# Start-up of the fused attention and FFN kernel: PE warm-up, load order, and the first K projection

A Trainium2 kernel in raw Bass, reviewed for correctness before it was run.

## The reference

~~~python
import numpy as np
import jax
import jax.numpy as jnp
def _softmax(x, axis=-1):
    return jax.nn.softmax(x, axis=axis)
def _gelu(x):
    return jax.nn.gelu(x, approximate=True)
def _silu(x):
    return jax.nn.silu(x)
def _sigmoid(x):
    return jax.nn.sigmoid(x)
def _layernorm(x, axis=-1, eps=1e-05):
    m = jnp.mean(x, axis=axis, keepdims=True)
    v = jnp.var(x, axis=axis, keepdims=True)
    return (x - m) / jnp.sqrt(v + eps)
def _scatter_add(tgt, idx, src, axis=0):
    return tgt.at[idx].add(src)
def _segment_sum(src, seg, n):
    return jax.ops.segment_sum(src, seg, n)
kernel_name = 'mk_seq_postln_d1_jaxref_r8_93a8d7'
def setup_inputs(seed: int=0):
    np.random.seed(seed)
    _w = jnp.asarray
    def _L0_attn_setup():
        import jax, jax.numpy as jnp
        import numpy as np
        H = 32
        G = 8
        D = 128
        HID = 512
        THETA = 10000.0
        def _rope(x, pos):
            half = D // 2
            inv_freq = 1.0 / THETA ** (jnp.arange(0, half, dtype=jnp.float32) / half)
            ang = pos[:, None].astype(jnp.float32) * inv_freq[None, :]
            cos = jnp.cos(ang)[None, None]
            sin = jnp.sin(ang)[None, None]
            x1, x2 = (x[..., :half], x[..., half:])
            return jnp.concatenate([x1 * cos - x2 * sin, x1 * sin + x2 * cos], axis=-1)
        key = jax.random.key(seed)
        ks = jax.random.split(key, 9)
        s = 0.02
        return {'hidden_states': jax.random.normal(ks[0], (1, 256, HID), jnp.float32), 'Wq': jax.random.normal(ks[1], (HID, H * D), jnp.float32) * s, 'bq': jnp.zeros((H * D,), jnp.float32), 'Wk': jax.random.normal(ks[2], (HID, G * D), jnp.float32) * s, 'bk': jnp.zeros((G * D,), jnp.float32), 'Wv': jax.random.normal(ks[3], (HID, G * D), jnp.float32) * s, 'bv': jnp.zeros((G * D,), jnp.float32), 'Wo': jax.random.normal(ks[4], (H * D, HID), jnp.float32) * s, 'bo': jnp.zeros((HID,), jnp.float32)}
    _L0_attn_in = _L0_attn_setup()
    def _L0_ffn_setup():
        import jax, jax.numpy as jnp
        import numpy as np
        SCALING = 16.0 / 8.0
        GAMMA = 1.0
        EPS = 1e-12
        key = jax.random.key(seed)
        ks = jax.random.split(key, 8)
        B, T, H, O = (4, 256, 512, 512)
        E_tot, E_act, r = (16, 4, 8)
        return {'x': jax.random.normal(ks[0], (B, T, H), jnp.float32), 'W_base': jax.random.normal(ks[1], (O, H), jnp.float32) * 0.02, 'b_base': jax.random.normal(ks[2], (O,), jnp.float32) * 0.02, 'lora_A': jax.random.normal(ks[3], (E_tot, r, H), jnp.float32) * 0.02, 'lora_B': jax.random.normal(ks[4], (E_tot, O, r), jnp.float32) * 0.02, 'router_W': jax.random.normal(ks[5], (E_tot, H), jnp.float32) * 0.02, 'router_b': jax.random.normal(ks[6], (E_tot,), jnp.float32) * 0.02, 'domain_prior': jax.random.uniform(ks[7], (E_tot,), jnp.float32), 'active': jnp.arange(E_act, dtype=jnp.int32)}
    _L0_ffn_in = _L0_ffn_setup()
    _d = {'L0_attn_hidden_states': _L0_attn_in['hidden_states'], 'L0_attn_Wq': _L0_attn_in['Wq'], 'L0_attn_bq': _L0_attn_in['bq'], 'L0_attn_Wk': _L0_attn_in['Wk'], 'L0_attn_bk': _L0_attn_in['bk'], 'L0_attn_Wv': _L0_attn_in['Wv'], 'L0_attn_bv': _L0_attn_in['bv'], 'L0_attn_Wo': _L0_attn_in['Wo'], 'L0_attn_bo': _L0_attn_in['bo'], 'L0_ffn_W_base': _L0_ffn_in['W_base'], 'L0_ffn_b_base': _L0_ffn_in['b_base'], 'L0_ffn_lora_A': _L0_ffn_in['lora_A'], 'L0_ffn_lora_B': _L0_ffn_in['lora_B'], 'L0_ffn_router_W': _L0_ffn_in['router_W'], 'L0_ffn_router_b': _L0_ffn_in['router_b'], 'L0_ffn_domain_prior': _L0_ffn_in['domain_prior'], 'L0_ffn_active': _L0_ffn_in['active']}
    _x0 = _d['L0_attn_hidden_states']
    _d['L0_attn_hidden_states'] = jax.random.normal(jax.random.fold_in(jax.random.key(seed), 1), (2, 512, 512), dtype=_x0.dtype)
    del _x0
    return _d
def reference(L0_attn_hidden_states, L0_attn_Wq, L0_attn_bq, L0_attn_Wk, L0_attn_bk, L0_attn_Wv, L0_attn_bv, L0_attn_Wo, L0_attn_bo, L0_ffn_W_base, L0_ffn_b_base, L0_ffn_lora_A, L0_ffn_lora_B, L0_ffn_router_W, L0_ffn_router_b, L0_ffn_domain_prior, L0_ffn_active):
    def _L0_attn_ref(hidden_states, Wq, bq, Wk, bk, Wv, bv, Wo, bo):
        import jax, jax.numpy as jnp
        import numpy as np
        H = 32
        G = 8
        D = 128
        HID = 512
        THETA = 10000.0
        def _rope(x, pos):
            half = D // 2
            inv_freq = 1.0 / THETA ** (jnp.arange(0, half, dtype=jnp.float32) / half)
            ang = pos[:, None].astype(jnp.float32) * inv_freq[None, :]
            cos = jnp.cos(ang)[None, None]
            sin = jnp.sin(ang)[None, None]
            x1, x2 = (x[..., :half], x[..., half:])
            return jnp.concatenate([x1 * cos - x2 * sin, x1 * sin + x2 * cos], axis=-1)
        B, S, _ = hidden_states.shape
        R = H // G
        q = hidden_states @ Wq + bq
        k = hidden_states @ Wk + bk
        v = hidden_states @ Wv + bv
        q = q.reshape(B, S, H, D).transpose(0, 2, 1, 3)
        k = k.reshape(B, S, G, D).transpose(0, 2, 1, 3)
        v = v.reshape(B, S, G, D).transpose(0, 2, 1, 3)
        pos = jnp.arange(S)
        q = _rope(q, pos)
        k = _rope(k, pos)
        qg = q.reshape(B, G, R, S, D)
        scores = jnp.einsum('bgrsd,bgtd->bgrst', qg, k) / jnp.sqrt(jnp.float32(D))
        causal = jnp.tril(jnp.ones((S, S), dtype=bool))
        scores = jnp.where(causal[None, None, None], scores, jnp.finfo(scores.dtype).min)
        probs = jax.nn.softmax(scores, axis=-1)
        ctx = jnp.einsum('bgrst,bgtd->bgrsd', probs, v)
        ctx = ctx.reshape(B, H, S, D).transpose(0, 2, 1, 3).reshape(B, S, H * D)
        return ctx @ Wo + bo
    def _L0_ffn_ref(x, W_base, b_base, lora_A, lora_B, router_W, router_b, domain_prior, active):
        import jax, jax.numpy as jnp
        import numpy as np
        SCALING = 16.0 / 8.0
        GAMMA = 1.0
        EPS = 1e-12
        y = jnp.einsum('bth,oh->bto', x, W_base) + b_base
        A = lora_A[active]
        Bm = lora_B[active]
        z = jnp.einsum('bth,erh->bter', x, A)
        contribs = jnp.einsum('bter,eor->bteo', z, Bm) * SCALING
        logits = jnp.einsum('bth,eh->bte', x, router_W) + router_b
        logits = logits[..., active]
        prior = domain_prior[active]
        alpha = jax.nn.softmax(jnp.log(prior + EPS) + logits / GAMMA, axis=-1)
        return y + jnp.einsum('bteo,bte->bto', contribs, alpha)
    x = L0_attn_hidden_states
    x = _layernorm(x + _L0_attn_ref(x, L0_attn_Wq, L0_attn_bq, L0_attn_Wk, L0_attn_bk, L0_attn_Wv, L0_attn_bv, L0_attn_Wo, L0_attn_bo), axis=-1)
    x = _layernorm(x + _L0_ffn_ref(x, L0_ffn_W_base, L0_ffn_b_base, L0_ffn_lora_A, L0_ffn_lora_B, L0_ffn_router_W, L0_ffn_router_b, L0_ffn_domain_prior, L0_ffn_active), axis=-1)
    return x
_drawn_inputs = setup_inputs
def setup_inputs(seed=0):
    import zlib
    import numpy as np
    out = dict(_drawn_inputs(seed))
    spreads = {'L0_attn_bq': (0.0, 0.8),
     'L0_attn_bk': (0.0, 0.8),
     'L0_attn_bv': (0.0, 0.1),
     'L0_attn_bo': (0.0, 0.1)}
    factors = {'L0_attn_Wq': 4.724,
     'L0_attn_Wk': 4.62,
     'L0_ffn_b_base': 3.238,
     'L0_ffn_router_W': 6.693,
     'L0_ffn_router_b': 200.0,
     'L0_ffn_domain_prior': 200.0}
    for name, (base, spread) in spreads.items():
        noise = np.random.default_rng([zlib.crc32(name.encode()), seed]).standard_normal(out[name].shape)
        drawn = base * np.exp(spread * noise) if base else spread * noise
        out[name] = jnp.asarray(drawn.astype(out[name].dtype))
    for name, factor in factors.items():
        out[name] = (out[name] * factor).astype(out[name].dtype)
    return out
~~~

## The kernel before

This version passed the check below.

Parts that the change does not touch are left out, as marked.

~~~python
import concourse.bass as bass
from concourse import mybir
from contextlib import ExitStack
F32 = mybir.dt.float32
F32R = mybir.dt.float32r
I32 = mybir.dt.int32
ALU = mybir.AluOpType
ACT = mybir.ActivationFunctionType
P = 128
B, S, HID = 2, 512, 512
H, G, D = 32, 8, 128
R = H // G
KT = HID // P
TT = S // P
NT = B * TT
STEPS = B * R
E, RANK = 16, 8
ER = E * RANK
WARM_UP = 8
ARW = 256
SCALE = float(D) ** -0.5
LORA_SCALING = 16.0 / 8.0
LN_EPS = 1e-05
PRIOR_EPS = 1e-12
BIG = 3.0e38
OFF = -1.0e37
SCOL = [0, 128, 384, 768, 1280]
PT_T1, PT_T0, PT_T2, PT_END = 0, 384, 896, 1152
PROJ_Q = [0, 2, 3, 5, 6, 8, 9, 11]
PROJ_KV = {0: 1, 2: 4, 4: 7, 6: 10}
PROJ_PER = 12
ROPES_UP_TO = [1, 2, 3, 4, 4, 5, 6, 7, 8, 9, 9, 10]
ROPE_Q = [0, 2, 3, 4, 5, 7, 8, 9]
ROPE_K = {0: 1, 4: 6}
ROPE_PER = 10
TR_P = [0, 3, 6, 9, 13, 16, 19, 22]
TR_V = {3: 12, 7: 25}
TR_PER = 26
SC_PER = 3
TR_ALL = 1 + TR_PER * (G - 1) + 25
PREP_A, PREP_RT, PREP_LB, N_PREP = 4, 5, 6, 7
LATE_Z = NT
def kv_shift(g, n):
    return 1 if isinstance(g, int) and g < 0 and n == 4 else 0
def q_shift(g, n):
    return -1 if isinstance(g, int) and g == G - 1 and n == 5 else 0
def proj_q(g, n):
    return 4 + PROJ_PER * g + PROJ_Q[n] + q_shift(g, n)
def bank_q(g, n):
    return (PROJ_Q[n] + q_shift(g, n)) % 2
def bank_kv(g, n):
    return (PROJ_KV[n] + kv_shift(g, n)) % 2
def ropes_before(g, j):
# ... lines 54 to 60 left out
N_FIRST = 3
def rope_slot(j):
    return (3 + j) % 2
PROJ_ALL = proj_q(G - 1, 5) + 1
ROPE_ALL = rope_q(G - 1, 5) + 1
def tr_no(g, j):
    return 1 + TR_PER * g + j
def layer_program(nc, x, wq, bq, wk, bk, wv, bv, wo, bo, w_base, b_base, lora_a, lora_b,
# ... lines 69 to 71 left out
    wq_v = wq.rearrange("(k p) n -> p k n", p=P)
    wk_v = wk.rearrange("(k p) n -> p k n", p=P)
    wv_v = wv.rearrange("(k p) n -> p k n", p=P)
    wo_v = wo.rearrange("(h d) n -> d h n", d=D)
    ctx = ExitStack()
    with ctx:
        def sb(name, shape, dt=F32):
            return ctx.enter_context(nc.sbuf_tensor(name, shape, dt))
        def ps(name):
            return ctx.enter_context(nc.psum_tensor(name, [P, 512], F32))
        def sem(name):
            return ctx.enter_context(nc.semaphore(name))
        xT_hi = sb("xT_hi", [P, KT, B * S], F32R)
        xT_lo = sb("xT_lo", [P, KT, B * S], F32R)
        acc = sb("acc", [P, NT, HID])
        wq_raw = sb("wq_raw", [P, KT, R * D])
        wk_raw = sb("wk_raw", [P, KT, D])
        wv_raw = sb("wv_raw", [P, KT, D])
        wo_raw = sb("wo_raw", [P, R, HID])
        wq_hi = sb("wq_hi", [P, R, KT, D], F32R)
        wq_lo = sb("wq_lo", [P, R, KT, D], F32R)
        wkv_hi = sb("wkv_hi", [P, 2, KT, D], F32R)
        wkv_lo = sb("wkv_lo", [P, 2, KT, D], F32R)
        wo_hi = sb("wo_hi", [P, R, HID], F32R)
        wo_lo = sb("wo_lo", [P, R, HID], F32R)
# ... lines 97 to 104 left out
        vT = sb("vT", [P, S])
        prob = sb("prob", [P, 2, SCOL[4]])
        pT_3 = sb("pT_3", [P, P])
        v_3 = sb("v_3", [P, B, D])
# ... lines 109 to 123 left out
        ids_sb = sb("ids_sb", [P, E])
        act_i = sb("act_i", [P, 4], I32)
        act_f = sb("act_f", [P, 4])
        cnt = sb("cnt", [P, 5, E])
        prior_sb = sb("prior_sb", [P, E])
        rb_sb = sb("rb_sb", [P, E])
        logit_c = sb("logit_c", [P, 4, E])
        neg_half = sb("neg_half", [P, TT])
        ln1_stats = sb("ln1_stats", [P, TT, 6])
        ln1_mv = sb("ln1_mv", [P, TT, 2])
        ln1_tmp = sb("ln1_tmp", [P, 6, TT])
        lnst = sb("lnst", [P, 2, 16])
        sms = sb("sms", [P, 3, TT])
        wb_raw, la_raw, lb_raw = wq_raw, wk_raw, wv_raw
        wbT_hi = wq_hi[:].rearrange("p r k d -> p r (k d)")
        wbT_lo = wq_lo[:].rearrange("p r k d -> p r (k d)")
        ar_hi = wkv_hi[:].rearrange("p a k d -> p (a k d)").rearrange("p (k c) -> p k c", c=ARW)
        ar_lo = wkv_lo[:].rearrange("p a k d -> p (a k d)").rearrange("p (k c) -> p k c", c=ARW)
        lbT_hi, lbT_lo = k_hi[:, 0, :], k_lo[:, 0, :]
        lb_jer = vT
        rt_raw = wo_raw[0:E, 0, :]
        warm = prob[:, 0, 0:P]
        zz = rope_rot
        zT_hi, zT_lo = q_hi, q_lo
        sm = rope_cos[:, 0, 0:4 * TT * E].rearrange("p (s t e) -> p s t e", s=4, t=TT)
        ps_proj = [ps("ps_proj0"), ps("ps_proj1")]
        ps_sc = [ps("ps_sc0"), ps("ps_sc1")]
        ps_tr = [ps("ps_tr0"), ps("ps_tr1")]
        ps_ctx = ps("ps_ctx")
        ps_out = ps("ps_out")
        ps_x = [*ps_tr, *ps_sc, ps_ctx, ps_out, ps_ctx, ps_out]
        ps_y = [ps_sc[0], ps_sc[1], ps_out, ps_ctx]
        x_in = [sem(f"x_in{i}") for i in range(TT)] + [sem("x_in_b1")]
        x_tr, x_hi_d, x_lo_d = sem("x_tr"), sem("x_hi_d"), sem("x_lo_d")
        ident_in, bias_in, rope_in, mask_in = sem("ident_in"), sem("bias_in"), sem("rope_in"), sem("mask_in")
        bo_in, prior_in, small_in = sem("bo_in"), sem("prior_in"), sem("small_in")
        wq_in, wk_in, wv_in, wo_in = [sem("wq_in0"), sem("wq_in1")], sem("wk_in"), sem("wv_in"), sem("wo_in")
        wb_in, la_in, lb_in, rt_in, bb_in = sem("wb_in"), sem("la_in"), sem("lb_in"), sem("rt_in"), sem("bb_in")
        out_done = sem("out_done")
        bias_tr, bias_done, acc_init = sem("bias_tr"), sem("bias_done"), sem("acc_init")
        const_done, warm_ready = sem("const_done"), sem("warm_ready")
        wq_hi_d, wq_lo_d = sem("wq_hi_d"), sem("wq_lo_d")
        wk_hi_d, wk_lo_d = sem("wk_hi_d"), sem("wk_lo_d")
        wv_hi_d, wv_lo_d = sem("wv_hi_d"), sem("wv_lo_d")
        wo_hi_d, wo_lo_d = sem("wo_hi_d"), sem("wo_lo_d")
        proj_done, evac_done = sem("proj_done"), sem("evac_done")
        cos_done, sin_done, rope_done = sem("cos_done"), sem("sin_done"), sem("rope_done")
        qk_hi_d, qk_lo_d = sem("qk_hi_d"), sem("qk_lo_d")
        sc_done, max_done, exp_done = sem("sc_done"), sem("max_done"), sem("exp_done")
        rinv_done, p_ready = sem("rinv_done"), sem("p_ready")
        tr_done, tr_hi_d, tr_lo_d = sem("tr_done"), sem("tr_hi_d"), sem("tr_lo_d")
        pv_done, ctx_hi_d, ctx_lo_d = sem("pv_done"), sem("ctx_hi_d"), sem("ctx_lo_d")
        wo_done, acc_done = sem("wo_done"), sem("acc_done")
        dve_chain, ln_done = sem("dve_chain"), sem("ln_done")
        stats_done, pool_chain, ve_done, rstd_done, x1b_done = sem("stats_done"), sem("pool_chain"), sem("ve_done"), sem("rstd_done"), sem("x1b_done")
        lb_sorted, pad_done, ln_prior, prior_eps = sem("lb_sorted"), sem("pad_done"), sem("ln_prior"), sem("prior_eps")
        z_done, nmx_done, e_done, zz_done = sem("z_done"), sem("nmx_done"), sem("e_done"), sem("zz_done")
        y_done, y_added, h2_done = sem("y_done"), sem("y_added"), sem("h2_done")
        prep_done, prep_hi_d, prep_lo_d = sem("prep_done"), sem("prep_hi_d"), sem("prep_lo_d")
        late_done, late_hi_d, late_lo_d = sem("late_done"), sem("late_hi_d"), sem("late_lo_d")
        def wait(eng, s, value):
            if isinstance(value, int) and value <= 0:
                return
            eng.wait_ge(s, value)
        def has(g):
            if not isinstance(g, int):
                return True, True, True
            return 1 <= g <= G, 0 <= g < G, g < G - 1
        def first(g):
            return isinstance(g, int) and g < 0
        def three(out_ap, w_hi, w_lo, m_hi, m_lo, first, last):
            nc.tensor.matmul(out_ap, w_hi, m_hi, start=first, stop=False)
            nc.tensor.matmul(out_ap, w_hi, m_lo, start=False, stop=False)
            return nc.tensor.matmul(out_ap, w_lo, m_hi, start=False, stop=last)
        def z_view(i):
            return ps_proj[(i % TT) // 2][:, (i % 2) * ARW:(i % 2 + 1) * ARW]
        def prep_view(k):
            full = ps_proj[k % 2][:]
            if k == PREP_RT:
                return full[:, 0:KT * E].rearrange("p (k c) -> p k c", k=KT)
            if k == PREP_A:
                return full.rearrange("p (k c) -> p k c", k=KT)
            return full.rearrange("p (j q) -> p j q", j=4) if k == PREP_LB else full
        def prep_dst(k, wbT, ar, lbT):
            if k == PREP_RT:
                return ar[:, :, ER:ER + E]
            if k == PREP_A:
                return ar[:, :, 0:ER]
            return lbT.rearrange("p (q j) -> p j q", j=4) if k == PREP_LB else wbT[:, k, :]
        PREP_LATE = (5, 6)
        def preps(g, n, place):
            return {(6, 0): (0, 1), (6, 2): (2,), (7, 0): (3,), (7, 1): (4,)}.get((n, place), ()) if (
                isinstance(g, int) and g == G - 1) else ()
        block = ctx.enter_context(nc.Block())
        @block.sync
        def _(sp):
            half = R * D // 2
            def wq_half(i, start):
                sp.dma_start(wq_raw[:, :, i * half:(i + 1) * half], wq_v[:, :, start]).then_inc(wq_in[i], 16)
            sp.dma_start(ident[:], ident_t).then_inc(ident_in, 16)
            sp.dma_start(prior_sb[:], prior.partition_broadcast(P)).then_inc(prior_in, 16)
            for i in range(TT):
                sp.dma_start(acc[:, i, :], x_v[:, i, :]).then_inc(x_in[i], 16)
            sp.dma_start(wk_raw[:], wk_v[:, :, 0:D]).then_inc(wk_in, 16)
            sp.dma_start(bias_rows[0:H, :], bq.rearrange("(h d) -> h d", d=D)).then_inc(bias_in, 16)
            sp.dma_start(bias_rows[H:H + G, :], bk.rearrange("(h d) -> h d", d=D)).then_inc(bias_in, 16)
            sp.dma_start(bias_rows[H + G:H + 2 * G, :], bv.rearrange("(h d) -> h d", d=D)).then_inc(bias_in, 16)
            wq_half(0, slice(0, half))
            sp.dma_start(cos_sb[:], cos_t).then_inc(rope_in, 16)
            sp.dma_start(sin_sb[:], sin_t).then_inc(rope_in, 16)
            sp.dma_start(wv_raw[:], wv_v[:, :, 0:D]).then_inc(wv_in, 16)
            sp.dma_start(row_bias[:], bo.partition_broadcast(P)).then_inc(bo_in, 16)
            sp.dma_start(acc[:, TT:NT, :], x_v[:, TT:NT, :]).then_inc(x_in[TT], 16)
            sp.dma_start(mask_sb[:], mask_t).then_inc(mask_in, 16)
            wq_half(1, slice(half, 2 * half))
            sp.dma_start(wo_raw[:], wo_v[:, 0:R, :]).then_inc(wo_in, 16)
            sp.dma_start(rb_sb[:], router_b.partition_broadcast(P)).then_inc(small_in, 16)
            sp.dma_start(act_i[:], active.partition_broadcast(P)).then_inc(small_in, 16)
            sp.dma_start(ids_sb[:], ids_t).then_inc(small_in, 16)
            with sp.Fori(1, G) as g:
                sp.wait_ge(wk_lo_d, g)
                sp.dma_start(wk_raw[:], wk_v[:, :, bass.ds(g * D, D)]).then_inc(wk_in, 16)
                sp.wait_ge(wv_lo_d, g)
                sp.dma_start(wv_raw[:], wv_v[:, :, bass.ds(g * D, D)]).then_inc(wv_in, 16)
                sp.wait_ge(wq_lo_d, g * R)
# ... lines 249 to 266 left out
            sp.wait_ge(out_done, 16 * NT)
        @block.scalar
        def _(act):
            act.wait_ge(prior_eps, 1)
            act.activation(logit_c[:, 1, :], logit_c[:, 0, :], ACT.Ln).then_inc(ln_prior, 1)
            act.wait_ge(const_done, 1)
            act.activation(sms[:, 0, :], neg_half[:], ACT.Exp)
            def x_high(i):
                act.wait_ge(x_tr, i + 1)
                act.activation(xT_hi[:, :, i * P:(i + 1) * P], ps_x[i][:].rearrange("p (k t) -> p k t", k=KT),
                               ACT.Copy).then_inc(x_hi_d, 1)
            def wq_high(g, h):
                wait(act, wq_in[h // 2], 16 * g + 16)
                act.activation(wq_hi[:, h, :, :], wq_raw[:, :, h * D:(h + 1) * D], ACT.Copy).then_inc(wq_hi_d, 1)
            def wk_high(g):
                wait(act, wk_in, 16 * g + 16)
                act.activation(wkv_hi[:, 0, :, :], wk_raw[:], ACT.Copy).then_inc(wk_hi_d, 1)
            def wv_high(g):
                wait(act, wv_in, 16 * g + 16)
                act.activation(wkv_hi[:, 1, :, :], wv_raw[:], ACT.Copy).then_inc(wv_hi_d, 1)
            x_high(0)
            x_high(1)
            wk_high(0)
            x_high(2)
            x_high(3)
            act.wait_ge(bias_tr, 1)
            act.activation(bias_cols[:], ps_out[:, 0:H + 2 * G], ACT.Copy).then_inc(bias_done, 1)
            wq_high(0, 0)
            wv_high(0)
            wq_high(0, 1)
            act.wait_ge(bias_done, 1)
            projs_due = act.alloc_register("projs_due")
            def projected(proj):
                if isinstance(proj, int):
                    wait(act, proj_done, proj + 1)
                else:
                    act.wait_ge(proj_done, projs_due)
                    act.reg_add(projs_due, projs_due, 1)
            def rotate(proj, rope, bank, slot, col):
                wait(act, rope_done, rope - 1)
                projected(proj)
                h = D // 2
                act.activation(rope_rot[0:h, slot, :], ps_proj[bank][h:D, :], ACT.Identity,
                               bias=bias_cols[h:D, bass.ds(col, 1)])
                act.activation(rope_rot[h:D, slot, :], ps_proj[bank][0:h, :], ACT.Identity,
                               bias=bias_cols[0:h, bass.ds(col, 1)]).then_inc(evac_done, 1)
            def k_high(g, n):
# ... lines 314 to 326 left out
            def step(g, n):
# ... lines 328 to 335 left out
                if cur:
# ... lines 337 to 342 left out
                    act.activation(pT_hi[:, PT_T0:PT_T2], ps_tr[TR_P[n] % 2][:], ACT.Copy).then_inc(tr_hi_d, 1)
                if isinstance(g, int) and g == 0 and n == 0:
                    x_high(TT + 2)
                    x_high(TT + 3)
                has_q = cur if n < 6 else nxt
                if has_q:
                    m = (n + 2) % STEPS
                    col = g * R + m % R if n < 6 else g * R + (R + m % R)
                    rotate(proj_q(g, n), rope_q(g, n), bank_q(g, n), rope_slot(ROPE_Q[n] + q_shift(g, n)), col)
                if first(g) and n == 6:
                    k_high(g, 5)
                for k in preps(g, n, 0):
# ... lines 355 to 360 left out
                def exps(i):
                    return act.activation(prob[:, slot, SCOL[i]:SCOL[i + 1]], prob[:, slot, SCOL[i]:SCOL[i + 1]],
                                          ACT.Exp, bias=negmax[:, slot, i:i + 1], scale=-1.0,
                                          accum_out=rowsum[:, slot, i:i + 1])
# ... lines 365 to 375 left out
                if n in (0, 4) and (cur if n == 0 else nxt):
                    col = g + H if n == 0 else g + (H + 1)
                    rotate(proj_kv(g, n), rope_k(g, n), bank_kv(g, n), rope_slot(ROPE_K[n] + kv_shift(g, n)), col)
                if n in (2, 6) and (cur if n == 2 else nxt):
                    wait(act, tr_done, (tr_no(g, TR_V[3]) if n == 6 else tr_no(g - 1, TR_V[7])) + 1)
                    projected(proj_kv(g, n))
                    col = g + (H + G) if n == 2 else g + (H + G + 1)
                    act.activation(vT[:], ps_proj[bank_kv(g, n)][:], ACT.Identity,
                                   bias=bias_cols[:, bass.ds(col, 1)]).then_inc(evac_done, 1)
                if ((n == 1 and cur) or (n == 5 and nxt)) and not first(g):
                    k_high(g, n)
                late_q = first(g) and n == 7
                if has_q and not late_q:
                    q_high(g, n)
                if first(g) and n == 6:
                    wq_high(0, 2)
                    wq_high(0, 3)
# ... lines 393 to 403 left out
                if cur and n == 3:
                    wait(act, wo_in, 16 * g + 16)
                    wait(act, wo_done, STEPS * g)
                    for h in range(R):
                        act.activation(wo_hi[:, h, :], wo_raw[:, h, :], ACT.Copy).then_inc(wo_hi_d, 1)
                if nxt and not first(g):
                    if n == 2:
                        wait(act, proj_done, proj_kv(g, 0) + 1)
                        wk_high(g + 1)
                    if n >= 4:
                        h = n - 4
                        wait(act, proj_done, proj_q(g, h + 2) + 1)
                        wq_high(g + 1, h)
                    if n == 5:
                        wait(act, proj_done, proj_kv(g, 2) + 1)
                        wv_high(g + 1)
            for g in (-1, 0):
# ... lines 421 to 431 left out
            def x1T_hi(i):
                act.wait_ge(late_done, i + 1)
                act.activation(xT_hi[:, :, i * P:(i + 1) * P], ps_tr[i % 2][:].rearrange("p (k t) -> p k t", k=KT),
                               ACT.Copy).then_inc(late_hi_d, 1)
            def zT_high(b):
                act.wait_ge(late_done, LATE_Z + b + 1)
                act.activation(zT_hi[:, b, :], ps_tr[b][:], ACT.Copy).then_inc(late_hi_d, 1)
            def router_exps(b):
                act.wait_ge(nmx_done, b + 1)
                for t in range(TT):
                    last = act.activation(sm[:, 1, t, :], sm[:, 0, t, :], ACT.Exp, bias=sms[:, 0, t:t + 1], scale=-1.0)
                last.then_inc(e_done, 1)
            for i in range(TT):
                x1T_hi(i)
            router_exps(0)
            for i in range(TT, NT):
                x1T_hi(i)
            zT_high(0)
            router_exps(1)
            zT_high(1)
        @block.gpsimd
        def _(pool):
            pool.memset(warm[:], 1.0).then_inc(warm_ready, 1)
            pool.memset(neg_half[:], -0.5).then_inc(const_done, 1)
            def low(dst, full, high):
                return pool.tensor_tensor(dst, full, high.bitcast(F32), ALU.subtract)
            def wq_low(g, h):
                wait(pool, wq_hi_d, g * R + h + 1)
                low(wq_lo[:, h, :, :], wq_raw[:, :, h * D:(h + 1) * D], wq_hi[:, h, :, :]).then_inc(wq_lo_d, 1)
            def wk_low(g):
                wait(pool, wk_hi_d, g + 1)
                low(wkv_lo[:, 0, :, :], wk_raw[:], wkv_hi[:, 0, :, :]).then_inc(wk_lo_d, 1)
            def wv_low(g):
                wait(pool, wv_hi_d, g + 1)
                low(wkv_lo[:, 1, :, :], wv_raw[:], wkv_hi[:, 1, :, :]).then_inc(wv_lo_d, 1)
            def init_acc(i):
                pool.wait_ge(x_tr, i + 1)
                pool.tensor_tensor(acc[:, i, :], acc[:, i, :], row_bias[:], ALU.add).then_inc(acc_init, 1)
            def sine(proj, r, slot):
                wait(pool, evac_done, proj + 1)
                pool.tensor_tensor(rope_rot[:, slot, :], rope_rot[:, slot, :], sin_sb[:], ALU.mult).then_inc(sin_done, 1)
            def step(g, n):
                prev, cur, nxt = has(g)
                has_k = (n == 1 and cur) or (n == 5 and nxt)
                if has_k:
                    r = rope_k(g, n - 1)
                    sl = rope_slot(ROPE_K[n - 1] + kv_shift(g, n - 1))
                    if not first(g):
                        sine(proj_kv(g, n - 1), r, sl)
                has_q = cur if n < 6 else nxt
                if has_q and not first(g):
                    sine(proj_q(g, n), rope_q(g, n), rope_slot(ROPE_Q[n] + q_shift(g, n)))
                if has_k:
# ... lines 485 to 491 left out
                if cur and n == 3:
                    for h in range(R):
                        wait(pool, wo_hi_d, g * R + h + 1)
                        low(wo_lo[:, h, :], wo_raw[:, h, :], wo_hi[:, h, :]).then_inc(wo_lo_d, 1)
                if nxt and not first(g):
                    if n == 2:
                        wk_low(g + 1)
                    if n >= 4:
                        wq_low(g + 1, n - 4)
                    if n == 5:
                        wv_low(g + 1)
                if first(g) and n == 6:
                    wq_low(0, 2)
                    wq_low(0, 3)
                if isinstance(g, int) and g == 0 and n >= TT:
                    init_acc(n)
                if isinstance(g, int) and g == G - 1 and n == 5:
                    pool.wait_ge(proj_done, proj_kv(g, 2) + 1)
                    pool.memset(ar_hi[:, :, ER + E:ARW].bitcast(F32), 0.0)
                    pool.memset(ar_lo[:, :, ER + E:ARW].bitcast(F32), 0.0).then_inc(pad_done, 1)
# ... lines 512 to 533 left out
            pool.wait_ge(bb_in, 16)
            pool.wait_ge(const_done, 1)
            def rstd(c, dst, var, tmp):
                pool.wait_ge(ve_done, c + 1)
                y, t0, t1, t2 = (tmp(j) for j in range(4))
                own = (c * 4 + 1, c * 4 + 2, c * 4 + 3, c * 4 + 4)
                pool.tensor_tensor(y, var, neg_half[:, 0:var.shape[-1]], ALU.pow).then_inc(pool_chain, 1)
                pool.wait_ge(pool_chain, own[0])
                pool.tensor_tensor(t0, var, y, ALU.mult).then_inc(pool_chain, 1)
                pool.wait_ge(pool_chain, own[1])
                pool.tensor_tensor(t1, t0, y, ALU.mult).then_inc(pool_chain, 1)
                pool.wait_ge(pool_chain, own[2])
                pool.tensor_scalar(t2, t1, -0.5, 1.5, ALU.mult, ALU.add).then_inc(pool_chain, 1)
                pool.wait_ge(pool_chain, own[3])
                pool.tensor_tensor(dst, t2, y, ALU.mult).then_inc(rstd_done, 1)
# ... lines 549 to 556 left out
        def _(dve):
# ... lines 558 to 577 left out
            def x_low(i):
                dve.wait_ge(x_hi_d, i + 1)
                cols = slice(i * P, (i + 1) * P)
                low(xT_lo[:, :, cols], ps_x[i][:].rearrange("p (k t) -> p k t", k=KT), xT_hi[:, :, cols]).then_inc(x_lo_d, 1)
            for i in range(TT):
                x_low(i)
            dve.wait_ge(bias_done, 1)
            dve.wait_ge(rope_in, 32)
            tiles_seen = dve.alloc_register("score_tiles")
            def rope_part1(proj, r, bank, slot, col):
                wait(dve, qk_lo_d, r - 1)
                wait(dve, evac_done, proj + 1)
# ... lines 590 to 599 left out
            def step(g, n):
                prev, cur, nxt = has(g)
                N = g * STEPS + n
# ... lines 603 to 628 left out
                has_s = cur if n < 7 else nxt
                def masked(i, bank, at):
                    w = (i + 1) * P
                    return nc.vector.tensor_tensor_reduce(
# ... lines 633 to 690 left out
            def add_previous(g, n):
                prev, cur, nxt = has(g)
                if (prev if n <= R else cur):
                    add_tile(g * STEPS + (n - R - 1), (n - R - 1) % STEPS)
                    if isinstance(g, int) and g * STEPS + (n - R - 1) >= STEPS * (G - 1):
                        tile_stats((n - R - 1) % STEPS)
            def prep_lo(k):
                wait(dve, prep_hi_d, k + 1)
                low(prep_dst(k, wbT_lo, ar_lo, lbT_lo), prep_view(k), prep_dst(k, wbT_hi, ar_hi, lbT_hi)).then_inc(prep_lo_d, 1)
            def tile_stats(i):
                dve.wait_ge(acc_done, STEPS * (G - 1) + i + 1)
                nc.vector.bn_stats(ln1_stats[:, i % TT, :], acc[:, i, :]).then_inc(stats_done, 1)
            def add_tile(w, tile, bank=None):
                if isinstance(w, int) and w < NT:
                    wait(dve, acc_init, w + 1)
                wait(dve, wo_done, w + 1)
                nc.vector.tensor_tensor(acc[:, tile, :], acc[:, tile, :], (bank or ps_out)[:], ALU.add).then_inc(acc_done, 1)
            for g in (-1, 0):
                for n in range(STEPS):
# ... lines 710 to 730 left out
            def x1T_low(i):
                cols = slice(i * P, (i + 1) * P)
                dve.wait_ge(late_hi_d, i + 1)
                low(xT_lo[:, :, cols], ps_tr[i % 2][:].rearrange("p (k t) -> p k t", k=KT), xT_hi[:, :, cols]).then_inc(late_lo_d, 1)
            def zT_low(b):
                dve.wait_ge(late_hi_d, LATE_Z + b + 1)
# ... lines 737 to 781 left out
            add_late(2)
            x1T_low(2)
            x1T_low(3)
            add_late(3)
            first_norm(1)
            router(0)
            for i in range(TT, NT):
                x1T_low(i)
            zT_low(0)
            router(1)
            finish_sum(0)
            finish_sum(1)
            finish_norm(0)
            for i in range(2, NT):
                finish_sum(i)
                finish_norm(i - 1)
                if i == 2:
                    zT_low(1)
            finish_norm(NT - 1)
        @block.tensor
        def _(pe):
            pe.wait_ge(warm_ready, 1)
            for _ in range(WARM_UP):
                nc.tensor.matmul(ps_proj[0][:, 0:P], warm, warm, start=True, stop=True)
            pe.wait_ge(ident_in, 16)
            def x_transpose(i):
                pe.wait_ge(x_in[min(i, TT)], 16)
                if i == TT + 1:
                    pe.wait_ge(bias_done, 1)
                if i >= TT + 2:
                    pe.wait_ge(x_lo_d, i - 1)
                for k in range(KT):
                    last = nc.tensor.transpose(ps_x[i][:, k * P:(k + 1) * P], acc[:, i, k * P:(k + 1) * P], ident[:])
                last.then_inc(x_tr, 1)
            for i in range(TT):
                x_transpose(i)
            pe.wait_ge(bias_in, 48)
            nc.tensor.transpose(ps_out[:, 0:H + 2 * G], bias_rows[:], ident[0:H + 2 * G, 0:H + 2 * G]).then_inc(bias_tr, 1)
            def project(w_hi, w_lo, b, bank):
                cols = slice(b * S, (b + 1) * S)
                for k in range(KT):
                    last = three(ps_proj[bank][:], w_hi[:, k, :], w_lo[:, k, :], xT_hi[:, k, cols], xT_lo[:, k, cols],
                                 k == 0, k == KT - 1)
                last.then_inc(proj_done, 1)
            def tr_free(g, j):
                wait(pe, tr_lo_d, tr_no(g, j) - 1)
            def proj_bank_free(g, j, number):
                wait(pe, evac_done, number - 1)
                wait(pe, cos_done, ropes_before(g, j))
            def project_kv(g, n):
                prev, cur, nxt = has(g)
                if n % 2 == 0 and (cur if n < 4 else nxt):
                    proj_bank_free(g, PROJ_KV[n] + kv_shift(g, n), proj_kv(g, n))
                    if isinstance(g, int) and g == 0 and n == 0:
                        wait(pe, x_lo_d, NT)
                    which = 0 if n in (0, 4) else 1
                    wait(pe, wk_lo_d if which == 0 else wv_lo_d, g + (1 if n < 4 else 2))
                    if isinstance(g, int) and g < 0 and n == 4:
                        wait(pe, x_lo_d, TT)
                    project(wkv_hi[:, which, :, :], wkv_lo[:, which, :, :], 1 if n < 4 else 0, bank_kv(g, n))
            def step(g, n):
                prev, cur, nxt = has(g)
                slot = n % 2
                def p_tile(t, i, at, bank):
                    c = SCOL[i] + t * P
                    return nc.tensor.transpose(ps_tr[bank][:, at:at + P], prob[:, slot, c:c + P], ident[:])
                if cur:
                    j = TR_P[n]
                    tr_free(g, j)
                    wait(pe, p_ready, g * STEPS + (n + 1))
                    p_tile(3, 3, 0, (1 + j) % 2)
                    for i in range(1, TT):
                        last = p_tile(1, i, i * P, (1 + j) % 2)
                    last.then_inc(tr_done, 1)
                    tr_free(g, j + 1)
                    for i in range(TT):
                        last = p_tile(0, i, i * P, j % 2)
                    last.then_inc(tr_done, 1)
                if cur if n < 6 else nxt:
                    m = (n + 2) % STEPS
                    b, h = m // R, m % R
                    proj_bank_free(g, PROJ_Q[n] + q_shift(g, n), proj_q(g, n))
                    if b == 0:
                        wait(pe, wq_lo_d, g * R + (R + h + 1) if n >= 6 else g * R + (h + 1))
                    project(wq_hi[:, h, :, :], wq_lo[:, h, :, :], b, bank_q(g, n))
                if first(g) and n == 6:
                    x_transpose(TT)
                    x_transpose(TT + 1)
                for k in preps(g, n, 0):
                    prep(k)
                early_out = isinstance(g, int) and g == G - 1 and n == 7
                if early_out:
                    out_heads(g, n, 0, R)
# ... lines 875 to 881 left out
                V0 = (g * STEPS + (n + 1)) * SC_PER
                def scores(i, bank, at):
                    w = P * (i + 1)
                    q = slice(i * P, (i + 1) * P)
                    if i == 0:
                        gq, nq = (g, n - 1) if n else (g - 1, 7)
                        sl = rope_slot(ROPE_Q[nq] + q_shift(gq, nq))
                        return nc.tensor.matmul(ps_sc[bank][:, at:at + w], rope_cos[:, sl, q], k_0[:, m // R, :],
                                                start=True, stop=True)
                    return three(ps_sc[bank][:, at:at + w], q_hi[:, m % 2, q], q_lo[:, m % 2, q],
                                 k_hi[:, m // R, 0:w], k_lo[:, m // R, 0:w], True, True)
                if has_s:
                    if first(g):
                        wait(pe, x_lo_d, TT)
                    wait(pe, qk_lo_d, (rope_q(g, n - 1) if n else rope_q(g - 1, 7)) + 1)
                    wait(pe, max_done, V0 - 1)
# ... lines 898 to 901 left out
                for k in preps(g, n, 1):
                    prep(k)
                late_kv = isinstance(g, int) and g == 0 and n < R
                if not late_kv:
                    project_kv(g, n)
# ... lines 907 to 919 left out
                if n in TR_V and (cur if n == 3 else nxt):
                    wait(pe, evac_done, proj_kv(g, n - 1) + 1)
                    tr_free(g, TR_V[n])
                    for t in range(TT):
                        last = nc.tensor.transpose(ps_tr[(1 + TR_V[n]) % 2][:, t * P:(t + 1) * P], vT[:, t * P:(t + 1) * P], ident[:])
                    last.then_inc(tr_done, 1)
                if first(g) and n == 7:
                    x_transpose(TT + 2)
                    x_transpose(TT + 3)
                if cur:
# ... lines 930 to 932 left out
                    for t, c in ((0, PT_T0), (1, PT_T1), (2, PT_T2)):
                        w = S - t * P
                        three(ps_ctx[:, t * P:S], v_hi[:, b, t, :], v_lo[:, b, t, :], pT_hi[:, c:c + w], pT_lo[:, c:c + w],
                              t == 0, False)
                    nc.tensor.matmul(ps_ctx[:, S - P:S], v_3[:, b, :], pT_3[:], start=False, stop=True).then_inc(pv_done, 1)
            def out_heads(g, n, h0, h1, bank=None):
                w, m = g * STEPS + (n - R), (n - R) % STEPS
                b, t = m // TT, m % TT
                if h0 == 0 and h1 > 0 and bank is None:
                    wait(pe, acc_done, w)
                for h in range(h0, h1):
                    if t == 0:
                        wait(pe, ctx_lo_d, g * STEPS + (h + 1 if b == 0 else h + 1 - R))
                    if m == 0:
                        wait(pe, wo_lo_d, g * R + (h + 1))
                    c = slice(t * P, (t + 1) * P)
                    last = three((bank or ps_out)[:], ctx_hi[:, b, h, c], ctx_lo[:, b, h, c], wo_hi[:, h, :], wo_lo[:, h, :],
                                 h == 0, h == R - 1)
                if h1 == R:
                    last.then_inc(wo_done, 1)
            def prep(k):
# ... lines 954 to 956 left out
                wait(pe, prep_lo_d, k - 1)
                bank = ps_proj[k % 2]
                if k < KT:
                    wait(pe, wb_in, 16)
# ... lines 961 to 1029 left out
            def lora(i):
                b, c = i // TT, slice(i % TT * P, (i % TT + 1) * P)
                wait(pe, late_lo_d, LATE_Z + b + 1)
                three(ps_y[i % TT][:], zT_hi[:, b, c], zT_lo[:, b, c], lbT_hi, lbT_lo, False, True).then_inc(y_done, 1)
            for t in range(TT - 1):
                out_late(t)
# ... lines 1036 to 1064 left out
_INS = ["attn_hidden_states", "attn_Wq", "attn_bq", "attn_Wk", "attn_bk", "attn_Wv", "attn_bv", "attn_Wo", "attn_bo",
        "ffn_W_base", "ffn_b_base", "ffn_lora_A", "ffn_lora_B", "ffn_router_W", "ffn_router_b", "ffn_domain_prior",
        "ffn_active"]
def _shape_constants():
# ... lines 1069 to 1076 left out
    return {"cos": np.concatenate([cos, cos]), "sin": np.concatenate([-sin, sin]), "ident": np.eye(P, dtype=f),
            "mask": mask, "ids": np.tile(np.arange(E, dtype=f), (P, 1))}
def kernel(**inputs):
# ... lines 1080 to 1085 left out
    for name, a in data:
        arrays[f"in_{name}"] = a
        args.append(nc.dram_tensor(f"in_{name}", a.shape, mybir.dt.from_np(a.dtype), kind="ExternalInput").ap())
    out = nc.dram_tensor("out_0", (B, S, HID), F32, kind="ExternalOutput").ap()
# ... lines 1090 to 1093 left out
~~~

## The change

The change shortens the time to the first useful projection. It drops the dummy warm-up matmuls with their buffer and semaphore, loads the first K weight slice right after the first token tile, and has ScalarE round that slice before the second token tile. The first K projection is split into two halves of 256 tokens, so TensorE can start once two transposed tiles have been split into high and low parts. Only the second half signals `proj_done`, so every later count stays as it was.

~~~diff
--- before.py
+++ after.py
@@ -15,9 +15,8 @@
 NT = B * TT
 STEPS = B * R
 E, RANK = 16, 8
 ER = E * RANK
-WARM_UP = 8
 ARW = 256
 SCALE = float(D) ** -0.5
 LORA_SCALING = 16.0 / 8.0
 LN_EPS = 1e-05
@@ -141,9 +140,8 @@
         ar_lo = wkv_lo[:].rearrange("p a k d -> p (a k d)").rearrange("p (k c) -> p k c", c=ARW)
         lbT_hi, lbT_lo = k_hi[:, 0, :], k_lo[:, 0, :]
         lb_jer = vT
         rt_raw = wo_raw[0:E, 0, :]
-        warm = prob[:, 0, 0:P]
         zz = rope_rot
         zT_hi, zT_lo = q_hi, q_lo
         sm = rope_cos[:, 0, 0:4 * TT * E].rearrange("p (s t e) -> p s t e", s=4, t=TT)
         ps_proj = [ps("ps_proj0"), ps("ps_proj1")]
@@ -160,9 +158,9 @@
         wq_in, wk_in, wv_in, wo_in = [sem("wq_in0"), sem("wq_in1")], sem("wk_in"), sem("wv_in"), sem("wo_in")
         wb_in, la_in, lb_in, rt_in, bb_in = sem("wb_in"), sem("la_in"), sem("lb_in"), sem("rt_in"), sem("bb_in")
         out_done = sem("out_done")
         bias_tr, bias_done, acc_init = sem("bias_tr"), sem("bias_done"), sem("acc_init")
-        const_done, warm_ready = sem("const_done"), sem("warm_ready")
+        const_done = sem("const_done")
         wq_hi_d, wq_lo_d = sem("wq_hi_d"), sem("wq_lo_d")
         wk_hi_d, wk_lo_d = sem("wk_hi_d"), sem("wk_lo_d")
         wv_hi_d, wv_lo_d = sem("wv_hi_d"), sem("wv_lo_d")
         wo_hi_d, wo_lo_d = sem("wo_hi_d"), sem("wo_lo_d")
@@ -223,9 +221,10 @@
             sp.dma_start(ident[:], ident_t).then_inc(ident_in, 16)
             sp.dma_start(prior_sb[:], prior.partition_broadcast(P)).then_inc(prior_in, 16)
             for i in range(TT):
                 sp.dma_start(acc[:, i, :], x_v[:, i, :]).then_inc(x_in[i], 16)
-            sp.dma_start(wk_raw[:], wk_v[:, :, 0:D]).then_inc(wk_in, 16)
+                if i == 0:
+                    sp.dma_start(wk_raw[:], wk_v[:, :, 0:D]).then_inc(wk_in, 16)
             sp.dma_start(bias_rows[0:H, :], bq.rearrange("(h d) -> h d", d=D)).then_inc(bias_in, 16)
             sp.dma_start(bias_rows[H:H + G, :], bk.rearrange("(h d) -> h d", d=D)).then_inc(bias_in, 16)
             sp.dma_start(bias_rows[H + G:H + 2 * G, :], bv.rearrange("(h d) -> h d", d=D)).then_inc(bias_in, 16)
             wq_half(0, slice(0, half))
@@ -284,10 +283,10 @@
             def wv_high(g):
                 wait(act, wv_in, 16 * g + 16)
                 act.activation(wkv_hi[:, 1, :, :], wv_raw[:], ACT.Copy).then_inc(wv_hi_d, 1)
             x_high(0)
+            wk_high(0)
             x_high(1)
-            wk_high(0)
             x_high(2)
             x_high(3)
             act.wait_ge(bias_tr, 1)
             act.activation(bias_cols[:], ps_out[:, 0:H + 2 * G], ACT.Copy).then_inc(bias_done, 1)
@@ -450,9 +449,8 @@
             router_exps(1)
             zT_high(1)
         @block.gpsimd
         def _(pool):
-            pool.memset(warm[:], 1.0).then_inc(warm_ready, 1)
             pool.memset(neg_half[:], -0.5).then_inc(const_done, 1)
             def low(dst, full, high):
                 return pool.tensor_tensor(dst, full, high.bitcast(F32), ALU.subtract)
             def wq_low(g, h):
@@ -799,11 +797,8 @@
                     zT_low(1)
             finish_norm(NT - 1)
         @block.tensor
         def _(pe):
-            pe.wait_ge(warm_ready, 1)
-            for _ in range(WARM_UP):
-                nc.tensor.matmul(ps_proj[0][:, 0:P], warm, warm, start=True, stop=True)
             pe.wait_ge(ident_in, 16)
             def x_transpose(i):
                 pe.wait_ge(x_in[min(i, TT)], 16)
                 if i == TT + 1:
@@ -816,14 +811,15 @@
             for i in range(TT):
                 x_transpose(i)
             pe.wait_ge(bias_in, 48)
             nc.tensor.transpose(ps_out[:, 0:H + 2 * G], bias_rows[:], ident[0:H + 2 * G, 0:H + 2 * G]).then_inc(bias_tr, 1)
-            def project(w_hi, w_lo, b, bank):
-                cols = slice(b * S, (b + 1) * S)
+            def project(w_hi, w_lo, b, bank, t0=0, t1=TT):
+                cols = slice(b * S + t0 * P, b * S + t1 * P)
                 for k in range(KT):
-                    last = three(ps_proj[bank][:], w_hi[:, k, :], w_lo[:, k, :], xT_hi[:, k, cols], xT_lo[:, k, cols],
+                    last = three(ps_proj[bank][:, t0 * P:t1 * P], w_hi[:, k, :], w_lo[:, k, :], xT_hi[:, k, cols], xT_lo[:, k, cols],
                                  k == 0, k == KT - 1)
-                last.then_inc(proj_done, 1)
+                if t1 == TT:
+                    last.then_inc(proj_done, 1)
             def tr_free(g, j):
                 wait(pe, tr_lo_d, tr_no(g, j) - 1)
             def proj_bank_free(g, j, number):
                 wait(pe, evac_done, number - 1)
@@ -835,11 +831,15 @@
                     if isinstance(g, int) and g == 0 and n == 0:
                         wait(pe, x_lo_d, NT)
                     which = 0 if n in (0, 4) else 1
                     wait(pe, wk_lo_d if which == 0 else wv_lo_d, g + (1 if n < 4 else 2))
-                    if isinstance(g, int) and g < 0 and n == 4:
-                        wait(pe, x_lo_d, TT)
-                    project(wkv_hi[:, which, :, :], wkv_lo[:, which, :, :], 1 if n < 4 else 0, bank_kv(g, n))
+                    weights = wkv_hi[:, which, :, :], wkv_lo[:, which, :, :]
+                    if first(g) and n == 4:
+                        for t in range(0, TT, 2):
+                            wait(pe, x_lo_d, t + 2)
+                            project(*weights, 0, bank_kv(g, n), t, t + 2)
+                    else:
+                        project(*weights, 1 if n < 4 else 0, bank_kv(g, n))
             def step(g, n):
                 prev, cur, nxt = has(g)
                 slot = n % 2
                 def p_tile(t, i, at, bank):
~~~

## The check

The check is the build for the chip, then a run in the instruction-level simulator with its race detector on. The run must end, and the outputs must be finite and agree with the reference within bounds. The ways it can end:

A. it passes
B. a data race: two accesses to the same memory (SBUF, PSUM or DRAM) that nothing orders, a PSUM bank conflict among them
C. a semaphore race: a wait that different increments can meet, or an increment or clear that is not ordered with a wait and can change what the wait sees
D. deadlock or hang: instructions wait on each other for ever, whether the build finds the cycle, the simulator stops, or the run times out
E. NaN or inf turns up in an output or on the way
F. wrong values: finite, but they differ from the reference by more than the check allows
G. a read of memory that was never written or still holds another tile's data, or an access out of bounds
H. the build refuses the kernel: no space, an operand or instruction that the hardware rules do not allow, or a check of the builder such as low-precision accumulation
I. the chip stops the program with an error

## The review, before the run

**Split projection, PSUM (highest risk).** For g = -1, n = 4 the bank is `(7 + 1) % 2 = 0`. The loop `for t in range(0, TT, 2)` calls `project` with (t0, t1) = (0, 2) and (2, 4).
- Output columns are 0:256 and 256:512 of `ps_proj[0]`. Moving columns of `xT_hi` and `xT_lo` are the same ranges, since b = 0.
- Each half runs 4 × 3 matmuls, with start only at k = 0 and stop only at k = 3. The halves follow each other and are never open together.
- The second half's start clears the written-bits of the whole bank. By the Trainium skill's PSUM page, this clears bits and not data. Nothing accumulates onto columns 0:256 afterwards, so those sums stand.
- Consecutive groups in one bank are already used in the version that passed. The four transposes of `x_transpose` share a bank. The score tiles (128 + 256 + 384 + 512 columns in the two `ps_sc` banks) must also share one.
- A moving width of 256 also occurs in `scores` at i = 1.

**`proj_done` count.** `if t1 == TT: last.then_inc(proj_done, 1)` increments once for the two halves, so the projection numbered 4 - 12 + 7 + 1 = 0 still yields one increment. All other callers use `t1 = TT` by default. ScalarE's `rotate` waits for `proj_done` 1, which is attached to the last matmul of the second half. Matmuls complete in issue order, so the first half is covered too. No reader of `ps_proj[0]` can start between the halves.

**Reads of xT.**
- The first half reads tiles 0 and 1 after `wait(pe, x_lo_d, t + 2)` = 2. Only `x_low` increments `x_lo_d`, in tile order, and each `x_low(i)` has waited for `x_hi_d >= i + 1`. Both the high and low parts of tiles 0 and 1 are therefore complete.
- The second half waits for 4, the old value. The later g = -1 projections at n = 6 and n = 7 come after it on PE and inherit that wait.

**Weights.** `wait(pe, wk_lo_d if which == 0 else wv_lo_d, ...)` still precedes both halves, with value -1 + 2 = 1. `wk_low(0)` waits for `wk_hi_d`, which follows `wk_in >= 16`. The chain is complete.

**ScalarE order.** The order is now `x_high(0)`, `wk_high(0)`, `x_high(1)`. `x_hi_d` still counts tiles 0, 1, 2, 3 in order, and `wk_hi_d` still gets one increment here. `wk_high(0)` waits only on a DMA that SP issues with no wait before it, so there is no cycle.

**SP order.** The `wk_raw` load is issued once, under `if i == 0`. `wk_in` still reaches 16 before the group loop, whose reload waits for `wk_lo_d >= g`. Each of the first four token tiles has its own `x_in` semaphore, so moving a DMA between them changes no count.

**Removed warm-up.**
- `warm` was a view of `prob[:, 0, 0:P]`. That range is score tile 0, which VectorE fills before ScalarE's exp and the probability transpose read it. The memset of ones supplied no needed value.
- `ps_proj[0]` loses its first writer, but its two halves write all 512 columns with start set before any read.
- `warm_ready` ordered only the pool memset against the warm-up matmuls. PE still waits for `ident_in` and `x_in` before its first transpose.
- `neg_half` still has its memset and `const_done`.

**Bank conflicts.** The first half may run while ScalarE and VectorE still read tiles 2 and 3. Those are in `ps_sc[0]` and `ps_sc[1]`, and the bias transpose is in `ps_out`. PE is writing `ps_proj[0]`, a different bank.

**Numerics.** Each output column sees the same twelve products in the same order.

**Least trusted place:** the second `start=True` in a bank that already holds a finished half. The closed groups and the absence of later accumulation settle it. A small remainder is a use of `warm` or `warm_ready` in lines not shown.

A 94%, B 1%, C 1%, D 1%, E 0.5%, F 1%, G 0.5%, H 0.8%, I 0.2%.
Forecast: A.

## The result

The version passed the check.

## Which parts matter

Each of these was run through the same check:

- the change without its part at lines 145 to 164 (from `warm = prob[:, 0, 0:P]`) of the kernel before: passed the check
- the change without its part at lines 227 to 227 (from `sp.dma_start(wk_raw[:], wk_v[:, :, 0:D]).then_inc(wk_in, 16)`) of the kernel before: passed the check
- the change without its part at lines 820 to 841 (from `def project(w_hi, w_lo, b, bank):`) of the kernel before: passed the check

## Why

The version passed. Three further runs, each with one part of the change left out, passed as well. No run has a broken variant, so the slips named below are reasoned from the code and were not run.

**Two groups in one PSUM bank.** For g = -1, n = 4 the two calls of `project(*weights, 0, bank_kv(g, n), t, t + 2)` write columns 0:256 and then 256:512 of `ps_proj[0]`, since `bank_kv` gives (7 + 1) % 2 = 0. Each call runs its whole loop over k before the other begins. The second half's start, at k == 0, clears the written-bits of the whole bank but leaves the data, as the Trainium skill's page "PSUM — Partial Sum Buffer" states. The first half's sums are complete by then and nothing adds to them again.

A small slip would be to put k outside and the halves inside, both with `k == 0` as start. The second start would then clear the first half's bits, and the first half's next matmul would overwrite instead of add. On a chip that gives finite wrong values (not run).

**What each half reads.** `wait(pe, x_lo_d, t + 2)` asks for 2, then 4. VectorE runs `x_low(i)` in order. Each call waits on `dve.wait_ge(x_hi_d, i + 1)` before it increments `x_lo_d`. A count of 2 therefore means that the high and low parts of tiles 0 and 1 are written, which are exactly columns 0:256. With `t + 1` the first half could read tile 1 while VectorE still wrote it, a data race (not run).

The weights are covered by the `wk_lo_d` wait, with value -1 + 2 = 1, ahead of both halves.

**One increment for two halves.** `if t1 == TT:` leaves a single `proj_done` increment, on the last matmul of the second half. All other callers take the default `t1=TT`. An increment in each half would let `projected` on ScalarE pass after 256 columns, while TensorE still wrote the same bank. It would also put every later count one ahead (not run).

**Load order and ScalarE order.** The `wk_raw` load of the first K slice is issued once, under `if i == 0`, and the printed SP code has no wait before it. In ScalarE's order `wk_high(0)` now precedes `x_high(1)`, but it needs only `wk_in` at 16. No cycle forms, and `x_hi_d` still counts the tiles in order.

The run that leaves out the part at line 227 passed with `wk_high(0)` already in its earlier place, so that order does not depend on the early load. The run that leaves out the part at lines 820 to 841 passed with one undivided projection, so the other parts do not depend on the split.

**The removed warm-up.** `warm` was a view of `prob`, and the warm-up matmuls were the first writers of `ps_proj[0]`. The simulator fills unwritten memory with NaN. The clean pass therefore shows that no checked result needed the ones in `prob` or the early write of the bank. The clean build also shows that no left-out line that runs still uses the names `warm` or `warm_ready`. The run that kept those two names passed too, so a semaphore and a view that nothing uses do no harm here.

**Not settled.** No run measures whether the change saves time. The definition of `proj_kv`, and the lines that fill `prob`, are left out above. The number 0 for the first K projection is inferred from `proj_q`, whose numbers 1 and 3 at n = 6 and n = 7 of g = -1 fit it.

## On a chip

The pass says nothing of speed: by the Trainium skill's page "TensorE: Matmul & The Clock Gate", the array starts at 1.2 GHz and speeds up only after about 3.4 µs of activity, so without the warm-up matmuls the first real work may run slower. Whether the earlier start outweighs that rests on nothing shown. No chip run is shown either, so correctness on a chip rests on the code's semaphore waits and on the start flag that opens each half.

## The review in hindsight

The forecast was right. The deciding step was the check that "the halves follow each other and are never open together", joined to the fact that a start clears bits and not data. That closes the main place where splitting an accumulation inside a bank could have changed values. The count of `proj_done` and the match of `x_lo_d` values 2 and 4 to tiles 0–1 and 2–3 close the ordering of the split, with the `wk_lo_d` wait ahead of both halves.

At least two statements went further than the printed lines. That VectorE fills score tile 0 of `prob` before any reader, and that the first K projection is number 0, both lean on code left out above. The review stated them as plain fact, though both are consistent with the pass. The remainder it kept, a leftover use of `warm` or `warm_ready`, is closed by the clean build.

## What to carry to other kernels

When one accumulation is split by columns within a PSUM bank, check that each part runs all its k steps before the next part's start flag, since that flag clears the written-bits of the whole bank in every quadrant its matmul writes. Then check that each part waits for at least the tiles its columns name, and, where the later counts are to stay as they were, that the completion semaphore still rises once, on the last part. When a warm-up or a dummy writer is removed, look for anything that relied on it as the first write of a buffer or bank.
